# A change to a kernel

A Trainium2 kernel in raw Bass. Each change is traced through the code before it is run; then its result is given, and at the end why.

## The inputs

The reference program's inputs, by name, type and shape:

~~~text
x: float32 [64, 256, 256]
adj: float32 [256, 256]
L0_gnn_W1: float32 [256, 512]
L0_gnn_W2: float32 [512, 1024]
L0_gnn_W3: float32 [1024, 256]
L1_gnn_W1: float32 [256, 128]
L1_gnn_b1: float32 [128]
L1_gnn_W2: float32 [128, 256]
L1_gnn_b2: float32 [256]
~~~

## The kernel

This version passes the check below. Parts that the changes do not touch are left out, as marked.

~~~python
from contextlib import ExitStack
import concourse.bass as bass
from concourse import mybir
F32 = mybir.dt.float32
ALU = mybir.AluOpType
ACT = mybir.ActivationFunctionType
AX = mybir.AxisListType
P = 128
N = 256
NB = N // P
LAST = N - 2
C0 = 16
KS = 20
ROUNDS = 2
REFINE = 2
ROUNDS_OF = 16
TWO_WAY = P // ROUNDS_OF
LN_EPS = 1e-5
HOUSE = 21
CONSTS = 15
TREE = 7
JOINS = 2 * TREE + 5
SLOTS2 = 8
LEVELS = 4
NEAR = 1e-12
DEFLATE = 0.45 * 8 * 2.0 ** -24 / 2 ** 0.5
def gnn_spectral_kernel(nc, x, adj, g_w1, g_w2, g_w3, s_w1, s_b1, s_w2, s_b2, out):
    B = x.shape[0]
    F = x.shape[2]
    H1 = g_w1.shape[1]
    H2 = g_w2.shape[1]
    HS = s_w1.shape[1]
    FB, H1B, H2B = F // P, H1 // P, H2 // P
    xrows = x.rearrange("n (b p) f -> n p b f", p=P)
    outrows = out.rearrange("n (b p) f -> n p b f", p=P)
    x1_dram = nc.dram_tensor("x1_dram", (B, N, F), F32, kind="Internal").ap()
    x1rows = x1_dram.rearrange("n (b p) f -> n p b f", p=P)
    with ExitStack() as ctx:
        def sb(name, shape):
            return ctx.enter_context(nc.sbuf_tensor(name, shape, F32))
        def pb(name, shape):
            return ctx.enter_context(nc.psum_tensor(name, shape, F32))
        def sem(name):
            return ctx.enter_context(nc.semaphore(name))
# ... lines 45 to 52 left out
        index = sb("index", [P, NB])
        w1 = sb("w1", [P, FB, H1])
        w2 = sb("w2", [P, H1B, H2])
        w3 = sb("w3", [P, H2B, F])
# ... lines 57 to 67 left out
        A = sb("A", [P, NB, N])
        tmp = sb("tmp", [P, NB, N])
        QT = sb("QT", [P, NB, N])
        V = sb("V", [P, NB, N])
# ... lines 72 to 101 left out
        step = sb("step", [P, 1])
# ... lines 103 to 105 left out
        Y = before_y[:, :].rearrange("p (n b) -> p n b", b=NB)
# ... lines 107 to 110 left out
        VT = shared[:, TREE * N + TREE * P:12 * N].rearrange("p (a n) -> p a n", a=3)
# ... lines 112 to 116 left out
        ahead = sb("ahead", [P, 5 * NB * N])
        hot, mul_up, mul_dn, up, dn = (ahead[:, NB * N * i:NB * N * (i + 1)].rearrange("p (b n) -> p b n", b=NB)
                                       for i in range(5))
        Z = sb("Z", [P, NB, N])
        Zsq = sb("Zsq", [P, NB, N])
# ... lines 122 to 125 left out
        T = sb("T", [P, NB, N])
        R = sb("R", [P, NB, N])
        E = sb("E", [P, NB, N])
# ... lines 129 to 132 left out
        U = sb("U", [P, NB, N])
        UT = sb("UT", [P, NB, N])
        xl = sb("xl", [P, 2, NB, F])
        xres = sb("xr", [P, 2, NB, F])
        xin = sb("xin", [P, SLOTS2, NB, F])
# ... lines 138 to 141 left out
        hid = sb("hid", [P, 2, NB, H1])
        agg2T = sb("agg2T", [P, 2, H1B, N])
        hid2T = sb("hid2T", [P, 2, H2B, N])
        g3 = sb("g3", [P, 2, NB, F])
        res = sb("res", [P, 2, NB, F])
# ... lines 147 to 153 left out
        usum = sb("usum", [P, NB])
        shift = delta
        floor = pad[:, 0:HS]
        ps = [pb(f"ps{i}", [P, 512]) for i in range(8)]
        p_x, p_q = ps[0], ps[1]
        ring = ps[4:8]
        p2 = [ps[0:4], ps[4:8]]
        load_adj, load_w = sem("load_adj"), sem("load_w")
        load_xl = [sem(f"load_xl{i}") for i in range(2)]
        load_xr = [sem(f"load_xr{i}") for i in range(2)]
        load_x1 = [sem(f"load_x1_{i}") for i in range(SLOTS2)]
        consts, transposed, deg_ready, deg_root = sem("consts"), sem("transposed"), sem("deg_ready"), sem("deg_root")
        dis_ready, dis_rows, qt_init, setup_v = sem("dis_ready"), sem("dis_rows"), sem("qt_init"), sem("setup_v")
# ... lines 167 to 178 left out
        w_ready, ln2_p, bias_rows = sem("w_ready"), sem("ln2_p"), sem("bias_rows")
        unit, evac, x1_ready, x1_saved = sem("unit"), sem("evac"), sem("x1_ready"), sem("x1_saved")
        ln2_v, h2_ready = sem("ln2_v"), sem("h2_ready")
        turned, turned_saved, projected, proj_saved = (
            sem("turned"), sem("turned_saved"), sem("projected"), sem("proj_saved"))
        spectral, spec_saved, back, back_saved = sem("spectral"), sem("spec_saved"), sem("back"), sem("back_saved")
        s_out, fin_ready, shifted, stored = sem("s_out"), sem("fin_ready"), sem("shifted"), sem("stored")
        LN_AT = (1, 5)
        FROM_ONE = (v_saved, house_v, sturm_v, vec_v, evac, x1_ready, fin_ready)
        primer = sb("primer", [P, len(FROM_ONE)])
        block = ctx.enter_context(nc.Block())
        def blocks(k0):
            return range(1 if k0 + 1 >= P else 0, NB)
        def columns(k0):
            return max(k0, P) if k0 + 1 >= P else k0
        GROUPS = [(0, 2, 11, 0.54), (2, 4, 11, 0.54), (4, 6, 12, 0.54), (6, 8, 12, 0.54), (8, 10, 12, 0.54),
                  (10, 11, 12, 0.54), (11, 14, 12, 0.54), (14, 17, 12, 0.54), (17, 19, 13, 0.54), (19, 21, 14, 0.54)]
        WITH_STEPS = GROUPS[-1][1]
        FIRST_STEP = [sum((b - a) * n for a, b, n, _ in GROUPS[:g]) for g in range(len(GROUPS))]
        TAIL = range(FIRST_STEP[-1] + (GROUPS[-1][1] - GROUPS[-1][0]) * GROUPS[-1][2], LAST)
        PAIRS = B // 2
        REFINE_AT, REFINE_EVERY, TURN_AT, VECTORS_AT = 14, 4, 56, 60
        FIRST_ROUND = WITH_STEPS + 2
        UNITS = [(s, j, q) for s, parts in
                 (("agg", 1), ("hid", NB), ("agg2", H1B // 2), ("hid2", H2B // 2), ("g3", 1), ("res", 1))
                 for j in range(2) for q in range(parts)]
        NU = len(UNITS)
        AT = {n: i for i, n in enumerate(UNITS)}
        SIZE = {"agg": 4, "hid": 4, "agg2": 4, "hid2": 8, "g3": 16, "res": 4}
        PARTS = {"agg": 1, "hid": 1, "agg2": 1, "hid2": 2, "g3": 4, "res": 1}
        FRAGS = [(i, p, PARTS[st]) for i, (st, _, _) in enumerate(UNITS) for p in range(PARTS[st])]
        WORK = [(i, m, SIZE[st] // (2 if st == "hid" else SIZE[st])) for i, (st, _, _) in enumerate(UNITS)
                for m in range(2 if st == "hid" else SIZE[st])]
        def beside(steps, share):
            filled = [([], []) for _ in range(steps)]
            total, done = sum(size for _, _, size in WORK), 0
            for i, m, size in WORK:
                step, place = divmod(done * steps / total, 1)
                filled[int(step)][int(place >= share)].append((i, m))
                done += size
            return filled
        REFLECTORS_AT = 10
        def completed(slot):
            return [i for i, m in slot if m == (2 if UNITS[i][0] == "hid" else SIZE[UNITS[i][0]]) - 1]
        @block.sync
        def _(sp):
            sp.dma_start(adj_sb[:, :, :], adj.rearrange("(b p) n -> p b n", p=P)).then_inc(load_adj, 16)
            for dst, src in ((w1, g_w1), (w2, g_w2), (w3, g_w3), (v1, s_w1)):
                sp.dma_start(dst[:, :, :], src.rearrange("(b p) n -> p b n", p=P)).then_inc(load_w, 16)
            sp.dma_start(v2[:, :], s_w2).then_inc(load_w, 16)
            sp.dma_start(c1[:, :], s_b1.rearrange("(p o) -> p o", o=1)).then_inc(load_w, 16)
            sp.dma_start(c2[:, :], s_b2.rearrange("(o n) -> o n", o=1).to_broadcast([P, F])).then_inc(load_w, 16)
            def load(dst, sems, pair):
                for j in range(2):
                    sp.dma_start(dst[:, j, :, :], xrows[bass.ds(2 * pair + j, 1), :, :, :]
                                 .rearrange("o p b f -> p (o b) f")).then_inc(sems[j], 16)
            def save_pair(pair):
                sp.wait_ge(x1_ready, 2 * pair + 3)
                for j in range(2):
                    sp.dma_start(x1rows[bass.ds(2 * pair + j, 1), :, :, :].rearrange("o p b f -> p (o b) f"),
                                 xres[:, j, :, :]).then_inc(x1_saved, 16)
                sp.wait_ge(x1_saved, 32 * pair + 32)
# ... lines 241 to 249 left out
            def load_one(b, slot):
                sp.dma_start(xin[:, slot, :, :], x1rows[bass.ds(b, 1), :, :, :]
                             .rearrange("o p b f -> p (o b) f")).then_inc(load_x1[slot], 16)
            def store_one(b, slot):
                sp.wait_ge(fin_ready, b + 2)
                sp.dma_start(outrows[bass.ds(b, 1), :, :, :].rearrange("o p b f -> p (o b) f"),
                             xin[:, slot, :, :]).then_inc(stored, 16)
                sp.wait_ge(stored, 16 * b + 16)
            for b in range(SLOTS2):
# ... lines 259 to 269 left out
        def _(pool):
# ... lines 271 to 278 left out
            for i, first in enumerate(FROM_ONE):
                pool.memset(primer[:, i:i + 1], 0.0).then_inc(first, 2 if first is evac else 1)
            pool.wait_ge(consts, 10)
            pool.affine_select(out=ident[:, :, :], in_=ident[:, :, :], compare_op=ALU.not_equal, fill=1.0, base=0,
# ... lines 283 to 292 left out
            def keep_reflector(k, b0):
                pool.wait_ge(v_ready, k + 1)
                pool.tensor_copy(Eb[:, bass.ds(k, 1)], sc[:, 4:5])
                pool.tensor_copy(V[:, b0:NB, bass.ds(k, 1)].squeeze(2), v[:, b0:NB]).then_inc(v_saved, 1)
            def ln_minus_mean(pair, j):
                st = stat[:, j, :, :]
                n = 2 * pair + j
                pool.wait_ge(ln_sum, n + 1)
                pool.tensor_tensor(st[:, 1, :], st[:, 0, :], coef[:, 0, :], ALU.mult).then_inc(ln_mean, 1)
            def ln_scale(pair, j):
                st = stat[:, j, :, :]
                n = 2 * pair + j
                pool.wait_ge(ln_sq, n + 1)
                pool.tensor_tensor(st[:, 3, :], st[:, 2, :], coef[:, 1, :], ALU.mult).then_inc(ln_p, 1)
                pool.wait_ge(ln_p, 4 * n + 1)
                pool.tensor_tensor(st[:, 3, :], st[:, 3, :], coef[:, 2, :], ALU.add).then_inc(ln_p, 1)
                pool.wait_ge(ln_p, 4 * n + 2)
                pool.tensor_tensor(st[:, 4, :], st[:, 3, :], mhalf[:, :], ALU.pow).then_inc(ln_p, 1)
                pool.wait_ge(ln_p, 4 * n + 3)
                pool.tensor_tensor(st[:, 5, :], st[:, 1, :], st[:, 4, :], ALU.mult).then_inc(ln_p, 1)
            def add_x(pair, j):
                pool.wait_ge(load_xr[j], 16 * pair + 16)
                pool.wait_ge(evac, NU * pair + AT["res", j, 0] + 3)
                pool.tensor_tensor(xres[:, j, :, :], xres[:, j, :, :], res[:, j, :, :], ALU.add).then_inc(x1_ready, 1)
            for j in range(2):
                ln_minus_mean(0, j)
# ... lines 319 to 355 left out
            def ln2_scalars(pair, s):
                b = 2 * pair + s
                pool.wait_ge(ln2_v, 4 * NB * pair + 4 * NB)
                pool.tensor_tensor(rs[:, s, 0, :], mv[:, s, :, 1], coef[:, 2, :], ALU.add).then_inc(ln2_p, 1)
                pool.wait_ge(ln2_p, 4 * b + 1)
                pool.tensor_tensor(rs[:, s, 1, :], rs[:, s, 0, :], mhalf[:, :], ALU.pow).then_inc(ln2_p, 1)
                pool.wait_ge(ln2_p, 4 * b + 2)
                pool.tensor_tensor(rs[:, s, 2, :], mv[:, s, :, 0], rs[:, s, 1, :], ALU.mult).then_inc(ln2_p, 1)
                pool.wait_ge(ln2_p, 4 * b + 3)
                pool.tensor_tensor(rs[:, s, 3, :], rs[:, s, 2, :], coef[:, 3, :], ALU.mult).then_inc(ln2_p, 1)
# ... lines 366 to 374 left out
        def _(act):
            act.wait_ge(deg_ready, 1)
            act.activation(small[:, 3, :], small[:, 2, :], ACT.Sqrt).then_inc(deg_root, 1)
            def step_root(k, c0):
                act.wait_ge(house_v, HOUSE * k + 2)
                act.activation(squares[:, c0:N], xr[:, c0:N], ACT.Square, accum_out=root_s[:, 0:1]).then_inc(sq, 1)
                act.wait_ge(sq, k + 1)
                act.activation(root_s[:, 1:2], root_s[:, 0:1], ACT.Sqrt, bias=tiny[:, 0:1]).then_inc(root, 1)
            def ln_sums(pair, j):
                act.wait_ge(load_xl[j], 16 * pair + 16)
                for b in range(NB):
                    ins = act.activation(h[:, j, b, :], xl[:, j, b, :], ACT.Copy, accum_out=stat[:, j, 0, b:b + 1])
                ins.then_inc(ln_sum, 1)
            def ln_squares(pair, j):
                act.wait_ge(ln_mean, 2 * pair + j + 1)
                for b in range(NB):
                    ins = act.activation(h[:, j, b, :], xl[:, j, b, :], ACT.Square,
                                         bias=stat[:, j, 1, b:b + 1], accum_out=stat[:, j, 2, b:b + 1])
                ins.then_inc(ln_sq, 1)
            def ln_apply(pair, j):
                act.wait_ge(ln_p, 4 * (2 * pair + j) + 4)
                for b in range(NB):
                    ins = act.activation(h[:, j, b, :], xl[:, j, b, :], ACT.Relu,
                                         bias=stat[:, j, 5, b:b + 1], scale=stat[:, j, 4, b:b + 1])
                ins.then_inc(h_ready, 1)
            LN = (ln_sums, ln_squares, ln_apply)
            def evacuate(pair, i):
                stage, j, q = UNITS[i]
                dst = {"agg": lambda: aggT[:, j, :, :], "hid": lambda: hid[:, j, q:q + 1, :],
                       "agg2": lambda: agg2T[:, j, 2 * q:2 * q + 2, :],
                       "hid2": lambda: hid2T[:, j, 2 * q:2 * q + 2, :],
                       "g3": lambda: g3[:, j, :, :], "res": lambda: res[:, j, :, :]}[stage]()
                act.wait_ge(unit, NU * pair + i + 1)
                if stage == "res":
                    act.wait_ge(x1_ready, 2 * pair + 1)
                act.activation(dst.rearrange("p a n -> p (a n)"), ring[i % 4][:, :],
                               ACT.Relu if stage in ("hid", "hid2") else ACT.Copy).then_inc(evac, 1)
            for j in range(2):
                for part in LN:
                    part(0, j)
            for (first, last, steps, share), k0 in zip(GROUPS, FIRST_STEP):
                work_beside = beside(steps, share)
                with act.Fori(first, last) as t:
                    for s in range(steps):
                        k = steps * t + (k0 - steps * first) + s
                        step_root(k, columns(k0))
                        for i in completed(work_beside[s - 1][1]) if s else []:
                            evacuate(t, i)
# ... lines 423 to 433 left out
            act.activation(VT[:, :, :].rearrange("p a n -> p (a n)"), ps[2][:, 0:3 * P],
                           ACT.Copy).then_inc(gram_saved, 1)
            def save_join(n):
                act.wait_ge(t_made, n + 1)
# ... lines 438 to 453 left out
            def normalise(pair, slot):
                for j in range(2):
                    act.wait_ge(ln2_p, 4 * (2 * pair + j) + 4)
                    for r in range(NB):
                        ins = act.activation(h2[:, (slot + j) % 4, r, :], xin[:, slot + j, r, :], ACT.Relu,
                                             bias=rs[:, j, 3, r:r + 1], scale=rs[:, j, 1, r:r + 1])
                    ins.then_inc(h2_ready, 1)
            def pair_body(pair, more, joins=False):
                for f, (i, part, parts) in enumerate(FRAGS):
                    if joins and 0 <= f - REFLECTORS_AT < JOINS:
                        save_join(f - REFLECTORS_AT)
                    if part < parts - 1:
                        continue
                    evacuate(pair, i)
                    for j in range(2):
                        if more and AT["hid2", j, 0] <= i < AT["hid2", j, 0] + len(LN):
                            LN[i - AT["hid2", j, 0]](pair + 1, j)
                    if not more and i == AT["hid2", 1, 2]:
                        normalise(0, 0)
# ... lines 473 to 481 left out
            def save_turned(pair):
                for j in range(2):
                    act.wait_ge(turned, 2 * pair + j + 1)
                    act.activation(h2T[:, j, :, :].rearrange("p a n -> p (a n)"), p2[j][0][:, :],
                                   ACT.Copy).then_inc(turned_saved, 1)
            def save_back(pair):
                for j in range(2):
                    act.wait_ge(back, 2 * pair + j + 1)
                    act.activation(backT[:, j, :], p2[j][2][:, 0:N], ACT.Copy).then_inc(back_saved, 1)
            def second(pair, q, more):
                if more > 0:
                    save_turned(pair + 1)
                save_back(pair)
                if more > 1:
                    normalise(pair + 2, 2 * ((q + 2) % (SLOTS2 // 2)))
# ... lines 497 to 504 left out
        def _(dve):
            count = [0]
            def link(ins):
                count[0] += 1
                ins.then_inc(setup_v, 1)
                dve.wait_ge(setup_v, count[0])
            def flat(t):
                return t[:, :, :].rearrange("p b n -> p (b n)")
            link(dve.memset(tiny[:, :], 1e-30))
# ... lines 514 to 522 left out
            link(dve.tensor_tensor(small[:, 1, :], small[:, 1, :], small[:, 0, :], ALU.subtract))
            dve.tensor_scalar(small[:, 2, :], small[:, 1, :], 1e-30, None, ALU.max).then_inc(deg_ready, 1)
            dve.wait_ge(deg_root, 1)
            link(dve.reciprocal(small[:, 4, :], small[:, 3, :]))
# ... lines 527 to 537 left out
            dve.wait_ge(dis_rows, 1)
            for b in range(NB):
                link(dve.scalar_tensor_tensor(tmp[:, b, :], tmp[:, b, :], small[:, 8, b:b + 1], p_q[:, 0:N],
                                              ALU.mult, ALU.mult))
                link(dve.scalar_tensor_tensor(A[:, b, :], ident[:, b, :], small[:, 9, b:b + 1], tmp[:, b, :],
                                              ALU.mult, ALU.add))
            def householder(k, c0, bl):
                b0, here, rest = bl[0], k + 1, slice(k + 1, N)
                def done(i):
                    dve.wait_ge(house_v, HOUSE * k + i + 1)
                def at(ins, n=1):
                    ins.then_inc(house_v, n)
                half, inv_len, h_, beta, inv_h, minus_inv_h, scaled, uq = (sc[:, i:i + 1] for i in range(1, 9))
                square, length = root_s[:, 0:1], root_s[:, 1:2]
                head = xr[:, here:here + 1]
                def first_update(b):
                    return dve.scalar_tensor_tensor(A[:, b, rest], p_q[:, rest], vn[:, b:b + 1], A[:, b, rest],
                                                    ALU.mult, ALU.add)
                def second_update(b):
                    return dve.scalar_tensor_tensor(A[:, b, rest], xr[:, rest], w[:, b:b + 1], A[:, b, rest],
                                                    ALU.mult, ALU.add)
# ... lines 559 to 584 left out
                done(10)
                dve.wait_ge(v_ready, k + 1)
                at(dve.tensor_scalar(vn[:, b0:NB], v[:, b0:NB], inv_h, -1.0, ALU.mult, ALU.mult))
                dve.wait_ge(q_ready, k + 1)
                at(dve.tensor_scalar(qn[:, b0:NB], qcol[:, b0:NB], inv_h, -1.0, ALU.mult, ALU.mult))
                at(dve.tensor_scalar(minus_inv_h, inv_h, -1.0, None, ALU.mult))
                done(11)
                dve.wait_ge(qrow, k + 1)
                at(dve.scalar_tensor_tensor(col[:, b0:NB], vn[:, b0:NB], p_q[:, here:here + 1], A[:, b0:NB, here],
                                            ALU.mult, ALU.add))
                done(13)
                at(dve.scalar_tensor_tensor(prods[:, NB - 1, rest], p_q[:, rest], minus_inv_h, xr[:, rest],
                                            ALU.mult, ALU.mult, accum_out=uq))
# ... lines 598 to 608 left out
                done(19)
                dve.tensor_tensor(xc[:, b0:NB], col[:, b0:NB], below[:, b0:NB, here],
                                  ALU.mult).then_inc(col_ready, 1)
                at(second_update(NB - 1), 1 if b0 < NB - 1 else 2)
            dve.wait_ge(house_v, 1)
            dve.tensor_tensor(xc[:, :], A[:, :, 0], below[:, :, 0], ALU.mult).then_inc(col_ready, 1)
            for (first, last, steps, _), k0 in zip(GROUPS, FIRST_STEP):
                for k in range(k0, k0 + steps * (last - first)):
                    householder(k, columns(k0), blocks(k0))
            dve.wait_ge(house_v, HOUSE * LAST + 1)
            dve.tensor_tensor(tmp[:, :, :], A[:, :, :], ident[:, :, :], ALU.mult).then_inc(diag_ready, 1)
            dve.wait_ge(diag_rows, 1)
            link(dve.tensor_copy(Db[:, :], p_q[:, 0:N]))
            dve.wait_ge(v_saved, LAST + 1)
            link(dve.tensor_scalar(Eb[:, 0:N - 2], Eb[:, 0:N - 2], -1.0, None, ALU.mult))
# ... lines 624 to 646 left out
                def at(ins):
                    ins.then_inc(sturm_v, 1)
                    sturm[0] += 1
                    return sturm[0]
                def minus_points(g):
                    i, n = ROUNDS_OF * g, ROUNDS_OF if g < TWO_WAY else 1
                    for d, diag in ((0, Db[:, i:i + n]), (1, Db[:, N - n - i:N - i][:, ::-1])):
                        ins = dve.tensor_tensor(piv[g % 2][:, 0:n, d, :],
                                                diag.unsqueeze(2).to_broadcast([P, n, W]),
                                                pts.unsqueeze(1).to_broadcast([P, n, W]), ALU.subtract)
                        made = at(ins)
                    return made
# ... lines 659 to 746 left out
            RF, QF = Rfb[:, 0:N - 1, :], Qfb[:, 1:N, :]
# ... lines 748 to 847 left out
            def statistics(j, slot, turn):
                dve.wait_ge(load_x1[slot], 16 * turn + 16)
                for r in range(NB):
                    dve.bn_stats(bn[:, j, r, :], xin[:, slot, r, :]).then_inc(ln2_v, 1)
            def aggregate(j):
                for r in range(NB):
                    dve.bn_aggr(mv[:, j, r, :], bn[:, j, r, :]).then_inc(ln2_v, 1)
            def first_statistics(pair):
                if pair > 0:
                    dve.wait_ge(ln2_v, 4 * NB * pair)
                    dve.wait_ge(h2_ready, 2 * pair)
                for j in range(2):
                    statistics(j, 2 * pair + j, 0)
                dve.wait_ge(ln2_v, 4 * NB * pair + 2 * NB)
                for j in range(2):
                    aggregate(j)
# ... lines 864 to 877 left out
            def save_proj(pair, j):
                dve.wait_ge(projected, 2 * pair + j + 1)
                dve.tensor_copy(proj[:, j, :, :].rearrange("p a d -> p (a d)"),
                                p2[j][1][:, 0:NB * HS]).then_inc(proj_saved, 1)
            def save_spec(pair, j):
                dve.wait_ge(spectral, 2 * pair + j + 1)
                dve.tensor_tensor(spec[:, j, :, :],
                                  p2[j][1][:, NB * HS:2 * NB * HS].rearrange("p (a d) -> p a d", a=NB),
                                  floor.unsqueeze(1).to_broadcast([P, NB, HS]), ALU.max).then_inc(spec_saved, 1)
            def add_shift(j, slot):
                dve.tensor_tensor(xin[:, slot, :, :], xin[:, slot, :, :], shift[:, :, :], ALU.add).then_inc(shifted, 1)
            def add_x1(pair, j, slot):
                dve.wait_ge(s_out, 2 * pair + j + 1)
                dve.wait_ge(shifted, 2 * pair + j + 1)
                dve.tensor_tensor(xin[:, slot, :, :], p2[j][3][:, :].rearrange("p (a n) -> p a n", a=NB),
                                  xin[:, slot, :, :], ALU.add).then_inc(fin_ready, 1)
            def body(pair, q, more, turn):
                for j in range(2):
                    save_proj(pair, j)
# ... lines 897 to 920 left out
        def _(pe):
# ... lines 922 to 927 left out
            ins.then_inc(transposed, 1)
            def row(dst, col, bl):
                for b in bl:
                    ins = pe.transpose(dst[:, P * b:P * b + P], col(b).to_broadcast([P, P]), ident[:, 0, 0:P])
                return ins
            pe.wait_ge(dis_ready, 1)
            row(p_q, lambda b: small[:, 7, b:b + 1], range(NB)).then_inc(dis_rows, 1)
            def group(dst, terms):
                return [(dst, a, b, n == 0, n == len(terms) - 1) for n, (a, b) in enumerate(terms)]
            def unit_matmuls(i):
# ... lines 938 to 956 left out
            BEFORE = {"hid": "agg", "agg2": "hid", "hid2": "agg2", "g3": "hid2", "res": "g3"}
            def unit_waits(pair, i):
                stage, j, _ = UNITS[i]
                if stage == "agg":
                    pe.wait_ge(h_ready, 2 * pair + j + 1)
                    pe.wait_ge(evac, NU * pair + j + 1)
                else:
                    need = max(n for n, (st, jj, _) in enumerate(UNITS) if st == BEFORE[stage] and jj == j)
                    pe.wait_ge(evac, NU * pair + max(need, i - 4) + 3)
            def work(pair, i, first, last):
                if first == 0:
                    unit_waits(pair, i)
                mms = unit_matmuls(i)
                for dst, a, b, start, stop in mms[first:last]:
                    ins = pe.matmul(dst, a, b, start=start, stop=stop)
                if last == len(mms):
                    ins.then_inc(unit, 1)
            def fragment(pair, f):
                i, part, parts = FRAGS[f]
                n = len(unit_matmuls(i)) // parts
                work(pair, i, n * part, n * part + n)
            def step_x(k, bl):
                pe.wait_ge(col_ready, k + 1)
                row(p_x, lambda b: xc[:, b:b + 1], bl).then_inc(xrow, 1)
            def step_q(k, bl):
                pe.wait_ge(q_ready, k + 1)
                row(p_q, lambda b: qcol[:, b:b + 1], bl).then_inc(qrow, 1)
            pe.wait_ge(load_w, 16 * 7)
            pe.wait_ge(w_ready, 1)
            for (first, last, steps, share), k0 in zip(GROUPS, FIRST_STEP):
                bl = blocks(k0)
                work_beside = beside(steps, share)
                with pe.Fori(first, last) as t:
                    for s in range(steps):
                        k = steps * t + (k0 - steps * first) + s
                        step_x(k, bl)
                        for i, m in work_beside[s][0]:
                            work(t, i, m, m + 1)
# ... lines 995 to 1022 left out
            def cross(l):
                if l == 0:
                    pe.wait_ge(t0_ready, 1)
                    pe.wait_ge(crossed_s, TREE)
                    pe.wait_ge(found_ready, 1)
                else:
                    pe.wait_ge(t_saved, 2 * l)
                for a in range(2):
                    ins = pe.matmul(ps[0][:, P * a:P * a + P], crossed[:, l, a, :], Tt[:, 0, a, :],
                                    start=True, stop=True)
                ins.then_inc(t_made, 1)
            def join(l):
                pe.wait_ge(t_saved, 2 * l + 1)
                for a in range(2):
                    upper, lower = ps[1][:, P * a:P * a + P], ps[1][:, N + P * a:N + P * a + P]
                    pe.matmul(upper, eye, Tt[:, 0, a, :], start=True, stop=False)
                    pe.matmul(upper, Tt[:, 1, a, :], Gn[:, a, :], start=False, stop=True)
                    pe.matmul(lower, eye, Tt[:, 1, a, :], start=True, stop=False)
                    ins = pe.matmul(lower, Gn[:, a, :], Tt[:, 1, a, :], start=False, stop=True)
                ins.then_inc(t_made, 1)
            def first_rows(_):
                pe.wait_ge(t_saved, 2 * TREE)
                pe.matmul(ps[0][:, 0:N], Tt[:, 0, 0, :], VT[:, 0:2, :].rearrange("p a n -> p (a n)"), start=True, stop=True).then_inc(t_made, 1)
            def first_applied(_):
                pe.wait_ge(t_saved, 2 * TREE + 1)
                for b in range(NB):
                    pe.matmul(ps[1][:, N * b:N * b + N], eye, ident[:, b, :], start=True, stop=False)
                    ins = pe.matmul(ps[1][:, N * b:N * b + N], VT[:, b, :], Rn[:, :], start=False, stop=True)
                ins.then_inc(t_made, 1)
            def second_rows(_):
                pe.wait_ge(t_saved, 2 * TREE + 2)
                pe.matmul(ps[0][:, 0:N], V[:, 1, P:2 * P], QT[:, 1, :], start=True, stop=True).then_inc(t_made, 1)
            def second_solved(_):
                pe.wait_ge(t_saved, 2 * TREE + 3)
                pe.matmul(ps[0][:, N:2 * N], Tt[:, 0, 1, :], M2[:, :], start=True, stop=True).then_inc(t_made, 1)
            def second_applied(_):
                pe.wait_ge(t_saved, 2 * TREE + 4)
                pe.matmul(ps[1][:, 0:N], eye, QT[:, 1, :], start=True, stop=False)
                pe.matmul(ps[1][:, 0:N], VT[:, 2, :], Xn[:, :], start=False, stop=True).then_inc(t_made, 1)
# ... lines 1062 to 1068 left out
            with pe.Fori(FIRST_ROUND + 1, PAIRS - 2) as t:
                for f in range(len(FRAGS)):
                    fragment(t, f)
            def product(bank, lhs, rhs):
                for m in range(NB):
                    for b in range(NB):
                        ins = pe.matmul(bank[:, N * m:N * m + N], lhs[:, b, P * m:P * m + P], rhs[:, b, :],
                                        start=b == 0, stop=b == NB - 1)
                return ins
            def eigenvalue_row():
                pe.wait_ge(lam_ready, 1)
                row(ps[3], lambda b: lam[:, b:b + 1], range(NB)).then_inc(lam_top, 1)
            def turn_z(n):
                pe.wait_ge(z_ready, n + 1)
                for b in range(NB):
                    for c in range(NB):
                        ins = pe.transpose(ps[0][:, N * c + P * b:N * c + P * b + P], Z[:, b, P * c:P * c + P],
                                           ident[:, 0, 0:P])
                ins.then_inc(z_turned, 1)
            def gram_and_tz(n):
                pe.wait_ge(zt_ready, n + 1)
                product(ps[1], Zt, Zt)
                product(ps[2], T, Zt).then_inc(gram, 1)
            def ztz(n):
                pe.wait_ge(tz_ready, n + 1)
                product(ps[0], Zt, up).then_inc(gram, 1)
            def correction(n):
                pe.wait_ge(e_ready, n + 1)
                product(ps[1], Z, E)
                product(ps[2], E, Z).then_inc(ze_ready, 1)
            def eigenvectors(_):
                pe.wait_ge(zt_ready, REFINE + 2)
                product(ps[1], QT, Zt)
                product(ps[2], Zt, QT).then_inc(u_made, 1)
                pe.matmul(ps[3][:, N:2 * N], c1[:, 0:1].to_broadcast([P, P]), v2[:, :], start=True, stop=True)
                pe.transpose(ps[3][:, 0:P], c1[:, 0:1].to_broadcast([P, P]), ident[:, 0, 0:P]).then_inc(bias_rows, 1)
# ... lines 1105 to 1107 left out
            BETWEEN = dict(zip(range(REFINE_AT, 2 * len(FRAGS), REFINE_EVERY), between))
# ... lines 1109 to 1115 left out
            def run(mms):
                for dst, a, b, start, stop in mms:
                    ins = pe.matmul(dst, a, b, start=start, stop=stop)
                return ins
            def turn_features(pair, s, start=False):
                for j in range(2):
                    if start and j:
                        pe.wait_ge(evac, NU * PAIRS + 2)
                    pe.wait_ge(h2_ready, 2 * pair + j + 1)
                    for f in range(FB):
                        for r in range(NB):
                            ins = pe.transpose(p2[j][0][:, N * f + P * r:N * f + P * r + P],
                                               h2[:, 2 * s + j, r, P * f:P * f + P], ident[:, 0, 0:P])
                    ins.then_inc(turned, 1)
# ... lines 1130 to 1158 left out
_INS = ["x", "adj", "L0_gnn_W1", "L0_gnn_W2", "L0_gnn_W3", "L1_gnn_W1", "L1_gnn_b1", "L1_gnn_W2", "L1_gnn_b2"]
_OUTS = [((64, 256, 256), "float32")]
def kernel(**inputs):
# ... lines 1162 to 1167 left out
    for name in _INS:
        a = _np.ascontiguousarray(inputs[name])
        arrays[f"in_{name}_dram"] = a
        args.append(nc.dram_tensor(f"in_{name}_dram", a.shape, _mybir.dt.from_np(a.dtype), kind="ExternalInput").ap())
    for i, (shape, dtype) in enumerate(_OUTS):
        dt = _mybir.dt.from_np(_np.dtype(dtype))
        args.append(nc.dram_tensor(f"out_{i}_dram", shape, dt, kind="ExternalOutput").ap())
# ... lines 1175 to 1178 left out
~~~

## The check

Each version is built for the chip and then run in the instruction-level simulator with its race detector on. The run must end, and the outputs must be finite and agree with the reference within bounds. A version can fail by a data race, a semaphore race, a deadlock, NaN or inf, wrong values, a read of memory that it has not written, or a refusal by the build. The simulator fills memory that was never written with NaN and refuses most reads of bytes that still belong to an earlier tile. The race detector takes semaphore waits and drains, with what follows from them, as order. Queue order serves between TensorE's matmuls and transposes, except in the row-tile case below; on another engine it does not order a compute instruction's write after an earlier compute instruction's read, whatever the distance. It also counts as data races, when nothing orders them, two engines on one PSUM bank and 32-partition quadrant, reads included; two matmuls from different row tiles of one tiling mode into one bank and quadrant; and two Pool instructions in which different Q7 cores both read or both write the same 16 partitions, the cores being counted from each operand's start partition. A wait on an engine's compute instruction covers its earlier compute instructions. Most reads of SBUF or PSUM bytes last written under another tensor's name are refused, padding included.

## Change 1, to the kernel above

~~~diff
--- before.py
+++ after.py
@@ -157,6 +157,7 @@
         ps = [pb(f"ps{i}", [P, 512]) for i in range(8)]
         p_x, p_q = ps[0], ps[1]
         ring = ps[4:8]
+        spare = ps[2:4]
         p2 = [ps[0:4], ps[4:8]]
         load_adj, load_w = sem("load_adj"), sem("load_w")
         load_xl = [sem(f"load_xl{i}") for i in range(2)]
@@ -182,6 +183,9 @@
         turned, turned_saved, projected, proj_saved = (
             sem("turned"), sem("turned_saved"), sem("projected"), sem("proj_saved"))
         spectral, spec_saved, back, back_saved = sem("spectral"), sem("spec_saved"), sem("back"), sem("back_saved")
+        sums_ready, prod, made, turn_s, added = (
+            sem("sums_ready"), sem("prod"), sem("made"), sem("turn_s"), sem("added"))
+        kept = sem("kept")
         s_out, fin_ready, shifted, stored = sem("s_out"), sem("fin_ready"), sem("shifted"), sem("stored")
         LN_AT = (1, 5)
         FROM_ONE = (v_saved, house_v, sturm_v, vec_v, evac, x1_ready, fin_ready)
@@ -217,6 +221,91 @@
                 filled[int(step)][int(place >= share)].append((i, m))
                 done += size
             return filled
+        SEVEN_FROM = 11
+        def seven(first):
+            return first >= SEVEN_FROM
+        def w2_block(half, out, k):
+            c = (2 * half + out) * N
+            return w2[:, 2 * k:2 * k + 2, c:c + N]
+        def weight_sum(half, n):
+            return xin[:, 4 * half + n - 1, :, :]
+        def moving_sum(n):
+            return ahead[:, NB * N * (n - 1):NB * N * n].rearrange("p (b n) -> p b n", b=NB)
+        def kept_product(i):
+            flat = lambda t: t[:, :, :].rearrange("p b n -> p (b n)")
+            return (ahead[:, 4 * NB * N:5 * NB * N], flat(Zsq), flat(Z), flat(T))[i]
+        S_TURNS = [(("S%d" % n), half) for half in range(2) for n in (1, 2, 3, 4)]
+        S_FIRST = 24
+        PRODUCTS = [("P1", 0), ("P1", 1), ("P2", 0), ("P2", 1)] + [(p, half) for half in range(2)
+                                                                  for p in ("P6", "P7", "P5", "P4", "P3")]
+        TO_KEEP = [("P1", 0), ("P1", 1), ("P7", 0), ("P7", 1)]
+        TO_ADD = [p for p in PRODUCTS if p not in TO_KEEP]
+        ADDS = [(("C11", half), ("P2", half)) for half in range(2)]
+        ADDS += [((name, half), (p, half)) for half in range(2)
+                 for name, p in (("U2", "P6"), ("U4", "P5"), ("U3", "P7"), ("C21", "P4"), ("C22", "P5"), ("C12", "P3"))]
+        ADD_AT = {name: n for n, (name, _) in enumerate(ADDS)}
+        FINS = [("C11", 0), ("C11", 1)] + [(name, half) for half in range(2) for name in ("C21", "C22", "C12")]
+        FIRST_G3, HID2_AT = AT["g3", 0, 0], AT["hid2", 0, 0]
+        WORK7 = [(i, m, size) for i, m, size in WORK if i < HID2_AT]
+        WORK7 += [(p, m, 1) for p in PRODUCTS for m in range(4)]
+        WORK7 += [(i, m, size) for i, m, size in WORK if i >= FIRST_G3]
+        EVICTIONS7 = [("evac", i) for i in range(HID2_AT)]
+        EVICTIONS7 += [("keep", 0), ("keep", 1), ("fin", 0), ("fin", 1), ("keep", 2), ("keep", 3)]
+        EVICTIONS7 += [("fin", n) for n in range(2, 8)]
+        EVICTIONS7 += [("evac", i) for i in range(FIRST_G3, NU)]
+        def hid2_block(name, half):
+            j, d = {"C11": (0, 0), "C21": (0, 2), "C22": (1, 2), "C12": (1, 0)}[name]
+            return hid2T[:, j, 4 * half + d:4 * half + d + 2, :].rearrange("p a n -> p (a n)")
+        def beside7(steps, share):
+            total, done, at = sum(size for _, _, size in WORK7), 0, {}
+            filled = [([], []) for _ in range(steps)]
+            for i, m, size in WORK7:
+                step, place = divmod(done * steps / total, 1)
+                place = int(place >= share)
+                filled[int(step)][place].append((i, m))
+                at.setdefault(i, []).append(2 * int(step) + place)
+                done += size
+            first, last = {i: p[0] for i, p in at.items()}, {i: p[-1] for i, p in at.items()}
+            def bucket(half_step):
+                return 4 * (half_step // 2) + 1 if half_step % 2 == 0 else 4 * (half_step // 2 + 1)
+            def after_bucket(b):
+                return 2 * (b // 4) if b % 4 == 0 else 2 * (b // 4) + 1
+            moving = after_bucket(bucket(last[HID2_AT - 1]))
+            turns = {("T", n): moving + n - 1 for n in range(1, 5)}
+            taken = {p: 1 for p in turns.values()}
+            p = moving + 4
+            for n, (_, product) in enumerate(ADDS):
+                p = max(p, after_bucket(bucket(last[product])))
+                while taken.get(p, 0) >= 1 + p % 2:
+                    p += 1
+                taken[p] = taken.get(p, 0) + 1
+                turns["add", n] = p
+            own = []
+            for kind, n in EVICTIONS7:
+                if kind == "evac":
+                    own.append(bucket(last[n]))
+                elif kind == "keep":
+                    own.append(bucket(last[TO_KEEP[n]]))
+                else:
+                    own.append(bucket(turns["add", ADD_AT[FINS[n]]]))
+            own = [max(own[:n + 1]) for n in range(len(own))]
+            where = {e: n for n, e in enumerate(EVICTIONS7)}
+            needs = [(first["P1", 0], ("evac", 6)), (first["P1", 1], ("evac", 7)),
+                     (first["P5", 0], ("keep", 0)), (first["P4", 0], ("keep", 1)), (first["P7", 1], ("keep", 2)),
+                     (first[FIRST_G3], ("fin", 2)), (first[FIRST_G3 + 1], ("fin", 7))]
+            for i in list(range(2, HID2_AT)) + [NU - 2, NU - 1]:
+                stage, j, _ = UNITS[i]
+                before = {"hid": "agg", "agg2": "hid", "res": "g3"}[stage]
+                needs.append((first[i], ("evac", max(n for n, (st, jj, _) in enumerate(UNITS)
+                                                     if st == before and jj == j))))
+            for half_step, e in needs:
+                limit = 4 * (half_step // 2) + 1 + half_step % 2
+                for n in range(where[e] + 1):
+                    own[n] = min(own[n], limit)
+            evictions = [[[], [], []] for _ in range(steps)] + [[[], [], []]]
+            for e, b in zip(EVICTIONS7, own):
+                evictions[b // 4][b % 4].append(e)
+            return filled, evictions, turns
         REFLECTORS_AT = 10
         def completed(slot):
             return [i for i, m in slot if m == (2 if UNITS[i][0] == "hid" else SIZE[UNITS[i][0]]) - 1]
@@ -409,10 +498,41 @@
                     act.wait_ge(x1_ready, 2 * pair + 1)
                 act.activation(dst.rearrange("p a n -> p (a n)"), ring[i % 4][:, :],
                                ACT.Relu if stage in ("hid", "hid2") else ACT.Copy).then_inc(evac, 1)
+            def keep_product(t, n, i):
+                act.wait_ge(prod, 4 * n + i + 1)
+                bank = (ring[2], ring[3], ring[1], ring[1])[i]
+                act.activation(kept_product(i), bank[:, :], ACT.Copy).then_inc(kept, 1)
+            def finish(t, n, i):
+                name, half = FINS[i]
+                act.wait_ge(added, len(ADDS) * n + ADD_AT[name, half] + 1)
+                act.activation(hid2_block(name, half), hid2_block(name, half), ACT.Relu).then_inc(evac, 1)
+            def evict7(t, e):
+                kind, i = e
+                if kind == "evac":
+                    evacuate(t, i)
+                elif kind == "keep":
+                    keep_product(t, t - SEVEN_FROM, i)
+                else:
+                    finish(t, t - SEVEN_FROM, i)
             for j in range(2):
                 for part in LN:
                     part(0, j)
             for (first, last, steps, share), k0 in zip(GROUPS, FIRST_STEP):
+                if seven(first):
+                    _, evictions, _ = beside7(steps, share)
+                    with act.Fori(first, last) as t:
+                        for s in range(steps):
+                            step_root(steps * t + (k0 - steps * first) + s, columns(k0))
+                            for e in evictions[s][0]:
+                                evict7(t, e)
+                            for j, at in enumerate(LN_AT):
+                                if 0 <= s - at < 6 and (s - at) % 2 == 0:
+                                    LN[(s - at) // 2](t + 1, j)
+                            for e in evictions[s][1] + evictions[s][2]:
+                                evict7(t, e)
+                        for e in evictions[steps][0]:
+                            evict7(t, e)
+                    continue
                 work_beside = beside(steps, share)
                 with act.Fori(first, last) as t:
                     for s in range(steps):
@@ -541,7 +661,41 @@
                                               ALU.mult, ALU.mult))
                 link(dve.scalar_tensor_tensor(A[:, b, :], ident[:, b, :], small[:, 9, b:b + 1], tmp[:, b, :],
                                               ALU.mult, ALU.add))
-            def householder(k, c0, bl):
+            def sum_of_weights(name, half):
+                n = int(name[1])
+                upper, lower = [w2_block(half, 0, k) for k in range(2)], [w2_block(half, 1, k) for k in range(2)]
+                a, b, op = {1: (lower[0], lower[1], ALU.add), 2: (weight_sum(half, 1), upper[0], ALU.subtract),
+                            3: (upper[0], lower[0], ALU.subtract), 4: (upper[1], weight_sum(half, 2), ALU.subtract)}[n]
+                if n in (2, 4):
+                    dve.wait_ge(sums_ready, 4 * half + n - 1)
+                dve.tensor_tensor(weight_sum(half, n), a, b, op).then_inc(sums_ready, 1)
+            def sum_of_moving(t, n):
+                q = t - SEVEN_FROM
+                a, b = {1: (agg2T[:, 1, 0:2, :], agg2T[:, 0, 0:2, :]), 2: (agg2T[:, 1, 2:4, :], moving_sum(1)),
+                        3: (agg2T[:, 1, 2:4, :], agg2T[:, 1, 0:2, :]), 4: (agg2T[:, 0, 2:4, :], moving_sum(2))}[n]
+                dve.wait_ge(evac, NU * t + (8, 9, 9, 9)[n - 1] + 3)
+                if n in (2, 4):
+                    dve.wait_ge(turn_s, 4 * q + n - 1)
+                dve.tensor_tensor(moving_sum(n), a, b, ALU.subtract).then_inc(turn_s, 1)
+            def add_products(t, n):
+                q = t - SEVEN_FROM
+                (name, half), product = ADDS[n]
+                bank = {"C11": spare[half], "U2": (ring[0], spare[1])[half], "U4": ring[2],
+                        "C21": (ring[3], ring[0])[half], "C12": (spare[0], ring[3])[half]}
+                p1, p7 = kept_product(half), kept_product(2 + half)
+                u3, u4 = hid2_block("C21", half), hid2_block("C12", half)
+                out, a, b = {"C11": (hid2_block("C11", half), p1, None), "U2": (p1, p1, None), "U4": (u4, p1, None),
+                             "U3": (u3, p1, p7), "C21": (u3, u3, None), "C22": (hid2_block("C22", half), u4, p7),
+                             "C12": (u4, u4, None)}[name]
+                if product in TO_ADD:
+                    dve.wait_ge(made, len(TO_ADD) * q + TO_ADD.index(product) + 1)
+                if name in ("C11", "U3"):
+                    dve.wait_ge(kept, 4 * q + (half if name == "C11" else 2 + half) + 1)
+                after = {"C11": None, "U2": "C11", "U4": "U2", "U3": "U2", "C21": "U3", "C22": "U4", "C12": "C22"}[name]
+                if after:
+                    dve.wait_ge(added, len(ADDS) * q + ADD_AT[after, half] + 1)
+                dve.tensor_tensor(out, a, bank[name][:, :] if b is None else b, ALU.add).then_inc(added, 1)
+            def householder(k, c0, bl, between=()):
                 b0, here, rest = bl[0], k + 1, slice(k + 1, N)
                 def done(i):
                     dve.wait_ge(house_v, HOUSE * k + i + 1)
@@ -588,6 +742,8 @@
                 dve.wait_ge(q_ready, k + 1)
                 at(dve.tensor_scalar(qn[:, b0:NB], qcol[:, b0:NB], inv_h, -1.0, ALU.mult, ALU.mult))
                 at(dve.tensor_scalar(minus_inv_h, inv_h, -1.0, None, ALU.mult))
+                for turn, arg, n in between:
+                    turn(arg, n)
                 done(11)
                 dve.wait_ge(qrow, k + 1)
                 at(dve.scalar_tensor_tensor(col[:, b0:NB], vn[:, b0:NB], p_q[:, here:here + 1], A[:, b0:NB, here],
@@ -612,9 +768,19 @@
                 at(second_update(NB - 1), 1 if b0 < NB - 1 else 2)
             dve.wait_ge(house_v, 1)
             dve.tensor_tensor(xc[:, :], A[:, :, 0], below[:, :, 0], ALU.mult).then_inc(col_ready, 1)
-            for (first, last, steps, _), k0 in zip(GROUPS, FIRST_STEP):
+            for (first, last, steps, share), k0 in zip(GROUPS, FIRST_STEP):
+                turns = beside7(steps, share)[2] if seven(first) else {}
                 for k in range(k0, k0 + steps * (last - first)):
-                    householder(k, columns(k0), blocks(k0))
+                    pair, which = divmod(k - k0, steps)
+                    here = [[(sum_of_moving if name == "T" else add_products, first + pair, n)
+                             for (name, n), p in turns.items() if p == 2 * which + place] for place in range(2)]
+                    householder(k, columns(k0), blocks(k0), here[0])
+                    for turn, arg, n in here[1]:
+                        turn(arg, n)
+                    if 0 <= k - S_FIRST < len(S_TURNS):
+                        if k == S_FIRST:
+                            dve.wait_ge(load_w, 16 * 7)
+                        sum_of_weights(*S_TURNS[k - S_FIRST])
             dve.wait_ge(house_v, HOUSE * LAST + 1)
             dve.tensor_tensor(tmp[:, :, :], A[:, :, :], ident[:, :, :], ALU.mult).then_inc(diag_ready, 1)
             dve.wait_ge(diag_rows, 1)
@@ -981,10 +1147,99 @@
             def step_q(k, bl):
                 pe.wait_ge(q_ready, k + 1)
                 row(p_q, lambda b: qcol[:, b:b + 1], bl).then_inc(qrow, 1)
+            def product_matmuls(p, half):
+                bank = {"P1": (ring[2], ring[3]), "P2": (spare[0], spare[1]), "P6": (ring[0], spare[1]),
+                        "P7": (ring[1], ring[1]), "P5": (ring[2], ring[2]), "P4": (ring[3], ring[0]),
+                        "P3": (spare[0], ring[3])}[p][half]
+                aggregated = [[agg2T[:, j, 2 * k:2 * k + 2, :] for k in range(2)] for j in range(2)]
+                left, right = {
+                    "P1": (w2_block(half, 0, 0), aggregated[0][0]), "P2": (w2_block(half, 0, 1), aggregated[0][1]),
+                    "P3": (weight_sum(half, 4), aggregated[1][1]), "P4": (w2_block(half, 1, 1), moving_sum(4)),
+                    "P5": (weight_sum(half, 1), moving_sum(1)), "P6": (weight_sum(half, 2), moving_sum(2)),
+                    "P7": (weight_sum(half, 3), moving_sum(3))}[p]
+                return sum([group(bank[:, N * c:N * c + N], [(left[:, d, P * c:P * c + P], right[:, d, :])
+                                                            for d in range(2)]) for c in range(2)], [])
+            def product_waits(t, n, p, half):
+                evicted = lambda i: pe.wait_ge(evac, NU * t + i + 3)
+                turned_sum = lambda i: pe.wait_ge(turn_s, 4 * n + i)
+                keeps = lambda i: pe.wait_ge(kept, 4 * n + i + 1)
+                adds = lambda name, h_: pe.wait_ge(added, len(ADDS) * n + ADD_AT[name, h_] + 1)
+                if p == "P1":
+                    evicted(6 + half)
+                elif p == "P2":
+                    evicted(7)
+                elif p == "P6":
+                    turned_sum(2)
+                    evicted(8)
+                    if half:
+                        adds("C11", 1)
+                elif p == "P7":
+                    turned_sum(3)
+                    evicted(9)
+                    if half:
+                        keeps(2)
+                elif p == "P5":
+                    turned_sum(1)
+                    keeps(0)
+                    if half:
+                        adds("U4", 0)
+                elif p == "P4":
+                    turned_sum(4)
+                    keeps(1)
+                    if half:
+                        adds("U2", 0)
+                else:
+                    evicted(9)
+                    adds(*(("C21", 0) if half else ("C11", 0)))
+            def product_work(t, n, p, half, m):
+                if m == 0:
+                    product_waits(t, n, p, half)
+                o, a, b, start, stop = product_matmuls(p, half)[m]
+                ins = pe.matmul(o, a, b, start=start, stop=stop)
+                if m == 0 and (p, half) == ("P3", 1):
+                    ins.then_inc(unit, len(FINS))
+                elif m == 3 and (p, half) in TO_KEEP:
+                    ins.then_inc(prod, 1)
+                elif m == 3:
+                    ins.then_inc(made, 1)
+            def g3_work(t, j, m):
+                i = FIRST_G3 + j
+                bank = ring[i % 4]
+                d, half = (0, 1, 4, 5, 2, 3, 6, 7)[m // 2], m % 2
+                if m == 0:
+                    pe.wait_ge(added, len(ADDS) * (t - SEVEN_FROM) + ADD_AT["U4", 1] + 1)
+                    pe.wait_ge(evac, NU * t + HID2_AT + (2, 7)[j] + 3)
+                if m == 12 and j == 0:
+                    pe.wait_ge(evac, NU * t + HID2_AT + 5 + 3)
+                ins = pe.matmul(bank[:, N * half:N * half + N], hid2T[:, j, d, P * half:P * half + P], w3[:, d, :],
+                                start=m == 0, stop=m >= 14)
+                if m == 15:
+                    ins.then_inc(unit, 1)
+            def work7(t, n, i, m):
+                if isinstance(i, tuple):
+                    product_work(t, n, i[0], i[1], m)
+                elif UNITS[i][0] == "g3":
+                    g3_work(t, UNITS[i][1], m)
+                else:
+                    work(t, i, m, m + 1)
             pe.wait_ge(load_w, 16 * 7)
             pe.wait_ge(w_ready, 1)
             for (first, last, steps, share), k0 in zip(GROUPS, FIRST_STEP):
                 bl = blocks(k0)
+                if seven(first):
+                    if first == SEVEN_FROM:
+                        pe.wait_ge(sums_ready, len(S_TURNS))
+                    work_beside, _, _ = beside7(steps, share)
+                    with pe.Fori(first, last) as t:
+                        for s in range(steps):
+                            k = steps * t + (k0 - steps * first) + s
+                            step_x(k, bl)
+                            for i, m in work_beside[s][0]:
+                                work7(t, t - SEVEN_FROM, i, m)
+                            step_q(k, bl)
+                            for i, m in work_beside[s][1]:
+                                work7(t, t - SEVEN_FROM, i, m)
+                    continue
                 work_beside = beside(steps, share)
                 with pe.Fori(first, last) as t:
                     for s in range(steps):
~~~

### Trace

1. Hunks in order.
- `spare = ps[2:4]` names PSUM banks 2 and 3.
- Six new semaphores: `sums_ready, prod, made, turn_s, added, kept`.
- Planning code: `w2_block`, `weight_sum` (in `xin`), `moving_sum` (in `ahead`), `kept_product` (`ahead`, `Zsq`, `Z`, `T`), `PRODUCTS`, `ADDS`, `FINS`, `WORK7`, `beside7`.
- ACT: `keep_product`, `finish`, `evict7`, and a new loop for groups with first >= 11.
- DVE: `sum_of_weights`, `sum_of_moving`, `add_products`; `householder` gains `between`, run before `done(11)`; the driver places turns by half step.
- PE: `product_matmuls`, `product_waits`, `product_work`, `g3_work`, `work7`, and a loop for groups from 11.

2. Sizes. `w2_block` takes `2 * k:2 * k + 2` for k of 0 and 1, so H1B = 4. Columns reach 3N + N = 1024, so H2B = 8. Units are agg 0-1, hid 2-5, agg2 6-9, hid2 10-17, g3 18-19, res 20-21, giving NU = 22 and HID2_AT = 10. FINS has 8 entries, which replaces the 8 hid2 evacuations. `ins.then_inc(unit, len(FINS))` takes `unit` from 10 to 18, which is what evacuating unit 18 builds on (`NU * pair + 19`). Counts agree.

3. Is the algebra right? Weight sums are S1 = A21+A22, S2 = S1-A11, S3 = A11-A21, S4 = A12-S2. Moving sums are T1 = B12-B11, T2 = B22-T1, T3 = B22-B12, T4 = B21-T2. Then C11 = P1+P2, U2 = P1+P6, U4 = U2+P5, U3 = U2+P7, C21 = U3+P4, C22 = U4+P7, C12 = U4+P3. T4 has its sign turned, and C21 adds P4, so the products match. C22 comes before C12, which overwrites U4, and C12 waits on C22.

4. Does `start=m == 0` in `g3_work` lose the second half of the bank? The Trainium skill's PSUM page says that `first_mm` clears the bits of the whole bank over the written quadrants, and that a later matmul overwrites where the bit is clear. m = 1 therefore overwrites columns 256-511, and later ones add. Closed as to the bits that `start` clears.

5. Bank ring[2] at g3 unit 18 (18 % 4 = 2). Its last reader is U4 of half 1, reading P5. The closing line is `pe.wait_ge(added, len(ADDS) * (t - SEVEN_FROM) + ADD_AT["U4", 1] + 1)`. ADDS is C11_0, C11_1, then six per half, so U4_1 is number 9. At t = 11 the wait asks for added >= 10. The data order is sound; the question is whether the DVE can reach that add while PE stands there.

6. `WORK7` by hand: agg 8, hid 16, agg2 16, products 56, g3 32, res 8, total 136. For group (11, 14, 12, 0.54) the position is done * 12 / 136, and half step = 2 * step + (fraction >= 0.54).
- Unit 9 ends at done 39: 3.44, half step 6.
- P2_0 ends at 51: 4.50, 8. P2_1 at 55: 4.85, 9.
- P6_0 at 59: 5.21, 10. P7_0 at 63: 5.56, 11. P5_0 at 67: 5.91, 11.
- P4_0 at 71: 6.26, 12. P3_0 at 75: 6.62, 13.
- P6_1 at 79: 6.97, 13. P7_1 at 83: 7.32, 14. P5_1 at 87: 7.68, 15.
- P4_1 at 91: 8.03, 16. P3_1 at 95: 8.38, 16.
- g3_0 starts at 96: 1152 / 136 = 8.47, below 0.54, so half step 16, that is `work_beside[8][0]`.

7. Turns. `after_bucket(bucket(h))` is h + 1 for both parities. `moving` = 7, so T1..T4 sit at 7, 8, 9, 10 and adds begin at 11. `while taken.get(p, 0) >= 1 + p % 2` allows one at an even place and two at an odd one.
- C11_0: 11. C11_1: 11. U2_0: 11 is full, so 12.
- U4_0: 13. U3_0: 13. C21_0: 14.
- C22_0: 15. C12_0: 15.
- U2_1: ready from 14, 15 is full, so 16.
- U4_1: ready from 16, 16 is full, so 17.
- U3_1: 17. C21_1: 18. C22_1 and C12_1: 19.

8. Where is place 17 on the DVE? `p == 2 * which + place` gives which = 8, place = 1, so U4_1 is in `here[1]`, issued after `householder(k, ..., here[0])` has been issued whole. Inside that householder stands `dve.wait_ge(qrow, k + 1)`. The increment of `qrow` comes from `step_q(k, bl)` on PE.

9. PE in step 8 of pair 11 issues `step_x(k, bl)`, then all of `work_beside[s][0]`, and only then `step_q(k, bl)`. The first list holds g3_0 from m = 0, and m = 0 waits for added >= 10. Places up to 16 hold adds 0 to 8, nine increments, so `added` can be at most 9. The tenth is behind the DVE's wait on `qrow` for the same k. PE waits for DVE, and DVE waits for PE's later transpose. Could another instruction raise either semaphore? `added` is raised only in `add_products`, and the printed `qrow` increment is in `step_q`; both queues take waits in order. The left-out part of `householder` cannot help: the `qrow` wait is printed and precedes the turn.

10. Does the plan guard against it? The `needs` list ties `first[FIRST_G3]` only to ACT's `("fin", 2)`, and moves evictions, not add turns. C21_0 is at 14, so fin 2 is in step 7 and is satisfied. Nothing ties the U4_1 turn to half step 16. The cycle stands.

11. Earlier waits in the same pair. P6_0 (half step 9) needs T2 at 8; P3_0 (12) needs C11_0 at 11; P6_1 (13) needs C11_1 at 11; P5_1 (14) needs U4_0 at 13; P4_1 (15) needs U2_0 at 12; P3_1 (16) needs C21_0 at 14. All these are reachable, so the run gets as far as g3_0. With 13 steps g3_0 starts at 9.18, but that group is never reached.

12. Other memory, briefly. `sums_ready` >= 8 precedes the products. `xin` is written by DVE before PE reads it; the full reload order is partly left out. P2's bank spare[0] was last read by C12_0, before the add that the previous g3 waits on. Kept products go from ACT to DVE through `kept`. `U2` writes over P1 only after C11, by the `after` wait. Each DVE add takes at most one PSUM input. No race or illegal operand appears before the stall.

13. Weighing: the circular wait in step 8 of pair 11 follows from fixed arithmetic and queue order, so it holds on every schedule. Uses of `ahead`, `Z`, `T` and `Zsq` in left-out lines are only open points. The forecast is a deadlock between PE's wait on `added` and DVE's wait on `qrow`.

Verdict before the run: it deadlocks (chance of passing: 4 in 100).

### Result

The version deadlocked.

~~~text
DeadlockException: Deadlock detected!
simulate(): machine quiescent with 11 timeline(s) still parked — deadlock:
  Core 0: PE waits for DVE, DVE waits for PE.
  The program has branches, so an instruction said to be still to come may never run.
  Core 0: PE is stuck at I-25342 (RegisterAlu, just before kernel.py:1214): added (Sem186) is 9 and must be >= 10. DVE I-12089 (TensorTensor, kernel.py:697) would add 1, but comes 9 instructions after I-12075, where DVE is stuck; 130 more instructions would add to it.
  Core 0: DVE is stuck at I-12075 (TensorScalarPtr, kernel.py:749): qrow (Sem128) is 136 and must be >= 137. PE I-25136 (Matmult, kernel.py:1097) adds 1 on each pass of its loop, and PE is stuck in that loop at I-25342; 50 more instructions would add to it.
  Core 0: PL is stuck at I-27860 (FusedRegOps, just before kernel.py:384): v_ready (Sem129) is 137 and must be >= 138. DVE I-12110 (TensorScalarPtr, kernel.py:734) would add 1, but comes 23 instructions after I-120
~~~

## Why change 1 failed

Another version passed the same check. Against the failing version (the hunks that bear on the fault; 3 others are left out):

~~~diff
--- before.py
+++ after.py
@@ -256,6 +256,8 @@
         def hid2_block(name, half):
             j, d = {"C11": (0, 0), "C21": (0, 2), "C22": (1, 2), "C12": (1, 0)}[name]
             return hid2T[:, j, 4 * half + d:4 * half + d + 2, :].rearrange("p a n -> p (a n)")
+        def g3_bank(j):
+            return ring[1 + j]
         def beside7(steps, share):
             total, done, at = sum(size for _, _, size in WORK7), 0, {}
             filled = [([], []) for _ in range(steps)]
@@ -487,7 +490,7 @@
                                          bias=stat[:, j, 5, b:b + 1], scale=stat[:, j, 4, b:b + 1])
                 ins.then_inc(h_ready, 1)
             LN = (ln_sums, ln_squares, ln_apply)
-            def evacuate(pair, i):
+            def evacuate(pair, i, bank=None):
                 stage, j, q = UNITS[i]
                 dst = {"agg": lambda: aggT[:, j, :, :], "hid": lambda: hid[:, j, q:q + 1, :],
                        "agg2": lambda: agg2T[:, j, 2 * q:2 * q + 2, :],
@@ -496,7 +499,7 @@
                 act.wait_ge(unit, NU * pair + i + 1)
                 if stage == "res":
                     act.wait_ge(x1_ready, 2 * pair + 1)
-                act.activation(dst.rearrange("p a n -> p (a n)"), ring[i % 4][:, :],
+                act.activation(dst.rearrange("p a n -> p (a n)"), (ring[i % 4] if bank is None else bank)[:, :],
                                ACT.Relu if stage in ("hid", "hid2") else ACT.Copy).then_inc(evac, 1)
             def keep_product(t, n, i):
                 act.wait_ge(prod, 4 * n + i + 1)
@@ -509,7 +512,7 @@
             def evict7(t, e):
                 kind, i = e
                 if kind == "evac":
-                    evacuate(t, i)
+                    evacuate(t, i, g3_bank(i - FIRST_G3) if UNITS[i][0] == "g3" else None)
                 elif kind == "keep":
                     keep_product(t, t - SEVEN_FROM, i)
                 else:
@@ -1203,16 +1206,19 @@
                 elif m == 3:
                     ins.then_inc(made, 1)
             def g3_work(t, j, m):
-                i = FIRST_G3 + j
-                bank = ring[i % 4]
-                d, half = (0, 1, 4, 5, 2, 3, 6, 7)[m // 2], m % 2
+                bank, n = g3_bank(j), t - SEVEN_FROM
+                half, which = divmod(m, H2B)
+                d = ((0, 1, 4, 5, 2, 3, 6, 7), range(H2B))[j][which]
                 if m == 0:
-                    pe.wait_ge(added, len(ADDS) * (t - SEVEN_FROM) + ADD_AT["U4", 1] + 1)
-                    pe.wait_ge(evac, NU * t + HID2_AT + (2, 7)[j] + 3)
-                if m == 12 and j == 0:
-                    pe.wait_ge(evac, NU * t + HID2_AT + 5 + 3)
+                    if j == 0:
+                        pe.wait_ge(kept, 4 * n + 4)
+                    else:
+                        pe.wait_ge(added, len(ADDS) * n + ADD_AT["U4", 1] + 1)
+                    pe.wait_ge(evac, NU * t + HID2_AT + (2, 4)[j] + 3)
+                if m == (6, 4)[j]:
+                    pe.wait_ge(evac, NU * t + HID2_AT + (5, 7)[j] + 3)
                 ins = pe.matmul(bank[:, N * half:N * half + N], hid2T[:, j, d, P * half:P * half + P], w3[:, d, :],
-                                start=m == 0, stop=m >= 14)
+                                start=which == 0, stop=which == H2B - 1)
                 if m == 15:
                     ins.then_inc(unit, 1)
             def work7(t, n, i, m):
~~~

The fault is a circular wait in pair 11, step 8, where k = 128 + 8 = 136. `WORK7` totals 136, so g3_0 begins at 96 * 12 / 136 = 8.47, the list that PE issues before `step_q(k, bl)`. Its m = 0 waits for `ADD_AT["U4", 1] + 1`, that is `added` >= 10. The planner puts adds 0 to 8 at places up to 16 and U4_1 at place 17, after the whole householder. That householder waits for `qrow` >= 137, which only the held-back `step_q` raises. The message shows these values: `added` 9 of 10, `qrow` 136 of 137. `needs` ties g3_0 only to an ACT eviction.

The repair moves g3_0 to `ring[1 + j]`, ring[1], whose last reader is the copy of P7_1, and waits on `kept` (`4 * n + 4`). By the planner lines printed here (a left-out hunk may alter them, so this is not certain), U4_1 is still at place 17, but only g3_1 needs it, in ring[2], from 112 * 12 / 136 = 9.88, half step 19. The cycle is gone, so this is a cure.

The deciding rule comes from the code's waits and the message: each queue stops at its wait. A chip would hang too (not run). The Trainium skill's page on debugging hangs names unsatisfiable semaphore waits as a cause.

The trace in hindsight. The cause and the forecast were both right. Steps 6 to 9 decided it: g3_0 in half step 16, U4_1 at place 17, nine adds possible against ten needed, and `qrow` held behind PE's list. Recounting the total of 136, the half steps, the add places, the add index 9, the 22 units and the earlier waits of step 11 gives the same numbers. The result settles that every earlier wait of pair 11 was met, and that no left-out line raises `added` or `qrow` in time. Step 12 rested partly on left-out lines for the reuse of `xin`, `ahead`, `Z`, `T` and `Zsq`; this run stops too early to settle that, though the printed hunks of the passing version leave those buffers as they are.

To carry over. When a planner spreads work over two in-order queues that also exchange signals each step, compute for each new cross-engine wait the place of the producer and of the waiter, and check that the producer does not stand behind a signal the waiter issues later. A PSUM bank's release by its last reader needs this check as much as a data operand does.
